# A change to a kernel

A Trainium2 kernel in raw Bass. Each change is traced through the code before it is run; then its result is given, and at the end why.

## The inputs

From the reference program:

~~~python
kernel_name = 'mk_decoder_preln_d1_seqx_r8_0a733c'
~~~

The reference program's inputs, by name, type and shape:

~~~text
x: float32 [32, 64, 512]
ctx_4096: float32 [32, 64, 512]
pos_BxS2: int32 [32, 64]
mask_BxSxS2_ik0: int32 [32, 64, 64]
L0_attn_w_q: float32 [512, 512]
L0_attn_w_k: float32 [512, 512]
L0_attn_w_v: float32 [512, 512]
L0_attn_w_o: float32 [512, 512]
L0_xattn_Wq: float32 [512, 4096]
L0_xattn_Wk: float32 [512, 1024]
L0_xattn_Wv: float32 [512, 1024]
L0_xattn_Wo: float32 [4096, 512]
L0_ffn_gate: float32 [8, 16]
L0_ffn_kernel: float32 [512, 512]
L0_ffn_bias: float32 [512]
L0_ffn_lora_A: float32 [16, 32, 512]
L0_ffn_lora_B: float32 [16, 512, 32]
L0_ffn_lora_A_shared: float32 [32, 512]
L0_ffn_lora_B_shared: float32 [512, 32]
~~~

## The kernel

This version passes the check below. Parts that the changes do not touch are left out, as marked.

~~~python
import numpy as np
import concourse.bass as bass
from concourse import mybir
F32 = mybir.dt.float32
F32R = mybir.dt.float32r
I32 = mybir.dt.int32
ALU = mybir.AluOpType
ACT = mybir.ActivationFunctionType
AX = mybir.AxisListType
P = 128
BATCH, SEQ, HIDDEN = 32, 64, 512
TOKENS = BATCH * SEQ
TILES = TOKENS // P
BLOCK = 512
NB = TOKENS // BLOCK
TPB = BLOCK // P
KC = HIDDEN // P
# ... lines 18 to 21 left out
SETS = 2
# ... lines 23 to 31 left out
def need(engine, semaphore, value):
    if not isinstance(value, int) or value > 0:
        engine.wait_ge(semaphore, value)
def exists(index, count):
    return not isinstance(index, int) or 0 <= index < count
def ds(start, size):
    return slice(start, start + size) if isinstance(start, int) else bass.ds(start, size)
def product3(nc, out, chunks, before=lambda c: None):
    last = len(chunks) - 1
    for c, (lh, ll, rh, rl) in enumerate(chunks):
        before(c)
        nc.tensor.matmul(out, lh, rh, start=(c == 0), stop=False)
        nc.tensor.matmul(out, lh, rl, start=False, stop=False)
        mm = nc.tensor.matmul(out, ll, rh, start=False, stop=(c == last))
    return mm
# ... lines 47 to 57 left out
class Memory:
    def __init__(self, nc, stack, prefix):
        self.nc, self.stack, self.prefix = nc, stack, prefix
    def sb(self, name, shape, dt=F32):
        return self.stack.enter_context(self.nc.sbuf_tensor(self.prefix + name, shape, dt))
    def ps(self, name, shape=(P, 512)):
        return self.stack.enter_context(self.nc.psum_tensor(self.prefix + name, list(shape), F32))
    def sem(self, name):
        return self.stack.enter_context(self.nc.semaphore(self.prefix + name))
class Norm:
    def __init__(self, buffers, semaphores, index):
        self.stats, self.mv, self.sd, self.rstd = buffers
        self.stat, self.var, self.root, self.norm = semaphores
        self.index = index
    def collect(self, nc, t):
        nc.vector.bn_stats(self.stats[:, ds(t, 1), :].squeeze(1) if not isinstance(t, int) else self.stats[:, t, :],
                           self.x[:, ds(t, 1), :].squeeze(1) if not isinstance(t, int) else self.x[:, t, :]).then_inc(self.stat, 1)
    def finish_vector(self, nc, dve):
        dve.wait_ge(self.stat, (self.index + 1) * TILES)
        for t in range(TILES):
            nc.vector.bn_aggr(self.mv[:, t, :], self.stats[:, t, :]).then_inc(self.var, 1)
        dve.wait_ge(self.var, self.index * (TILES + 1) + TILES)
        nc.vector.tensor_scalar(self.sd[:, :], self.mv[:, :, 1], EPS, None, ALU.add).then_inc(self.var, 1)
        dve.wait_ge(self.root, self.index + 1)
        nc.vector.reciprocal(self.rstd[:, :], self.sd[:, :]).then_inc(self.norm, 1)
        dve.wait_ge(self.norm, self.index + 1)
    def finish_scalar(self, nc, act):
        act.wait_ge(self.var, (self.index + 1) * (TILES + 1))
        nc.scalar.activation(self.sd[:, :], self.sd[:, :], ACT.Sqrt).then_inc(self.root, 1)
    def apply(self, nc, out, t):
        return nc.vector.tensor_scalar(out, self.x[:, ds(t, 1), :].squeeze(1) if not isinstance(t, int) else self.x[:, t, :],
                                       self.mv[:, ds(t, 1), 0], self.rstd[:, ds(t, 1)], ALU.subtract, ALU.mult)
def transpose_chunks(nc, out, src, ident):
# ... lines 91 to 186 stand in the diff
        ITS = G1 * NB
        BB = BLOCK // SEQ
        UNITS, UB = 2, BB // 2
        PARTS, PB = 4, BB // 4
# ... lines 191 to 194 left out
        w_hi = {w: m.sb(f"w{w}_hi", [P, KC, P], F32R) for w in "qk"}
        w_lo = {w: m.sb(f"w{w}_lo", [P, KC, P], F32R) for w in "qk"}
        wo_raw = m.sb("wo_raw", [P, HIDDEN])
        wo_hi, wo_lo = m.sb("wo_hi", [P, HIDDEN], F32R), m.sb("wo_lo", [P, HIDDEN], F32R)
        heads = m.sb("heads", [P, 2 * SETS])
        q_x = [m.sb(f"q_x{i}", [P, BB, SETS, SEQ]) for i in range(2)]
# ... lines 201 to 214 stand in the diff
        heads_in, zeroed = m.sem("heads_in"), m.sem("zeroed")
        done = {"q": m.sem("q_done"), "k": m.sem("k_done")}
        q_spread, k_spread = m.sem("q_spread"), m.sem("k_spread")
        s_done, s_max, s_shifted = m.sem("s_done"), m.sem("s_max"), m.sem("s_shifted")
        p_exp, p_sum, p_inv, p_norm, p_turned, pt_copied = (m.sem(n) for n in ("p_exp", "p_sum", "p_inv", "p_norm", "p_turned", "pt_copied"))
        v_placed, v_moved, pv_done, out_hi, out_lo, y_done, y_added = (m.sem(n) for n in ("v_placed", "v_moved", "pv_done", "out_hi", "out_lo", "y_done", "y_added"))
        block = stack.enter_context(nc.Block())
        def projection_bank(w, it):
            return ps_p[1] if w == "k" and it < 2 else ps_qk
# ... lines 224 to 227 left out
        def value_parts(it, r, j):
            g, tiles = group_of(it), slice(block_of(it) * TPB, (block_of(it) + 1) * TPB)
            src = v1[r * SEQ:(r + 1) * SEQ, tiles, g * P:(g + 1) * P].rearrange("p t (c j d) -> p t c j d", j=2, d=D1)
            dst = v_x[it % 2][j * SEQ:(j + 1) * SEQ, :, :, j * D1:(j + 1) * D1].rearrange("p (t r) c d -> p t r c d", r=2)
# ... lines 232 to 237 stand in the diff
                sp.dma_start(raw["q"][:, :, :], wq_dram[:, :, g * P:(g + 1) * P]).then_inc(raw_in["q"], 16)
                need(sp, ready["k"], g)
                sp.dma_start(raw["k"][:, :, :], wk_dram[:, :, g * P:(g + 1) * P]).then_inc(raw_in["k"], 16)
                need(sp, ready["o"], g)
                sp.dma_start(wo_raw[:, :], wo_dram[g * P:(g + 1) * P, :]).then_inc(raw_in["o"], 16)
        def split_hi(act, w, g, after, count):
            need(act, raw_in[w], (g + 1) * 16)
            need(act, after, count)
            dst, src = (wo_hi[:, :], wo_raw[:, :]) if w == "o" else (w_hi[w][:, :, :], raw[w][:, :, :])
            nc.scalar.activation(dst, src, ACT.Copy).then_inc(part_hi[w], 1)
        def split_lo(dve, w, g):
            need(dve, part_hi[w], g + 1)
            if w == "o":
                sub = nc.vector.tensor_tensor(wo_lo[:, :], wo_raw[:, :], wo_hi[:, :], ALU.subtract)
            else:
                sub = nc.vector.tensor_tensor(w_lo[w][:, :, :], raw[w][:, :, :], w_hi[w][:, :, :], ALU.subtract)
            sub.then_inc(ready[w], 1)
        @block.tensor
# ... lines 256 to 261 stand in the diff
                    need(pe, q_spread, it)
                else:
                    need(pe, k_spread, it + 1)
                tokens = slice(block_of(it) * BLOCK, (block_of(it) + 1) * BLOCK)
                product3(nc, projection_bank(w, it)[:, :], [(w_hi[w][:, c, :], w_lo[w][:, c, :], xt_hi[:, c, tokens], xt_lo[:, c, tokens])
                                           for c in range(KC)]).then_inc(done[w], 1)
            def scores(n):
                it, first = n // UNITS, n % UNITS * UB
                need(pe, q_spread, it + 1)
                need(pe, k_spread, it + 1)
                need(pe, s_shifted, n)
                for b in range(UB):
                    for r in range(ROWS):
                        rows = slice(r * SPAN, (r + 1) * SPAN)
                        mm = nc.tensor.matmul(ps_s[:, r, b * SETS * SEQ:(b + 1) * SETS * SEQ],
                                              q_x[it % 2][rows, first + b, :, :].rearrange("p e q -> p (e q)"),
                                              k_x[it % 2][rows, first + b, :, :].rearrange("p m k -> p (m k)"), start=True, stop=True)
                mm.then_inc(s_done, 1)
            def turn(j):
# ... lines 281 to 286 stand in the diff
                tr.then_inc(p_turned, 1)
            def mix(j):
                it, u = j // PARTS, j % PARTS
                need(pe, pt_copied, j + 1)
# ... lines 291 to 294 left out
                for i in range(PB):
                    b = u * PB + i
                    for c in range(HPG1 // 2):
                        r, e = c // SETS, c % SETS
                        mm = nc.tensor.matmul(ps_o[c * 2 * D1:(c + 1) * 2 * D1, b * SEQ:(b + 1) * SEQ], v_x[it % 2][:, b, c, :],
                                              pt[j % 2][:, r * PB + i, e * SEQ:(e + 1) * SEQ], start=True, stop=True)
                mm.then_inc(pv_done, 1)
            def output(it, t):
                need(pe, out_lo, it + 1)
                need(pe, ready["o"], group_of(it) + 1)
# ... lines 305 to 316 stand in the diff
                    mix(2 * n - 2)
                    mix(2 * n - 1)
                turn(2 * n)
                turn(2 * n + 1)
                if n + 2 < UNITS_ALL:
                    scores(n + 2)
                if it + 2 < ITS:
                    project("kq"[w], it + 2)
# ... lines 325 to 332 left out
        def _(act):
            def spread_q(it):
                need(act, done["q"], it + 1)
                need(act, s_done, (it - 1) * UNITS)
                for e in range(SETS):
                    c = nc.scalar.activation(q_x[it % 2][:, :, e, :], projection_bank("q", it)[:, :].rearrange("p (b q) -> p b q", q=SEQ), ACT.Copy,
                                             scale=heads[:, e:e + 1])
                c.then_inc(q_spread, 1)
            def spread_k(it):
                need(act, done["k"], it + 1)
                need(act, s_done, (it - 1) * UNITS)
                for j in range(SETS):
                    c = nc.scalar.activation(k_x[it % 2][:, :, j, :], projection_bank("k", it)[:, :].rearrange("p (b q) -> p b q", q=SEQ), ACT.Copy,
                                             scale=heads[:, SETS + j:SETS + j + 1])
                c.then_inc(k_spread, 1)
            def exponentials(n):
                need(act, s_shifted, n + 1)
                need(act, p_norm, n * 2)
                nc.scalar.activation(p[:, :, :], s[:, :, :], ACT.Exp, scale=SCALE).then_inc(p_exp, 1)
            def copy_turned(j):
                need(act, p_turned, j + 1)
                need(act, pv_done, j - 1)
# ... lines 355 to 372 stand in the diff
                if w == 0 and it > 0:
                    outputs_hi(it - 1)
                copy_turned(2 * n)
                copy_turned(2 * n + 1)
                if w == 0 and b == 1 and g > 0:
                    split_hi(act, "o", g, y_done, (it - 1) * TPB)
                if n + 2 < UNITS_ALL:
                    exponentials(n + 2)
                if it + 2 < ITS:
                    if w == 0:
                        spread_k(it + 2)
# ... lines 384 to 391 left out
        def _(dve):
            def shift(n):
                sc = ps_s.rearrange("p r (j k) -> p (r j) k", k=SEQ)
                need(dve, s_done, n + 1)
                nc.vector.tensor_reduce(mx[:, :], sc, AX.X, ALU.max).then_inc(s_max, 1)
                need(dve, s_max, n + 1)
                need(dve, p_exp, n)
                nc.vector.tensor_tensor(s[:, :, :], sc, mx[:, :].unsqueeze(2).broadcast_to([P, COLS, SEQ]),
                                        ALU.subtract).then_inc(s_shifted, 1)
# ... lines 401 to 405 left out
                nc.vector.reciprocal(inv[:, :], total[:, :]).then_inc(p_inv, 1)
            def outputs_lo(it):
                need(dve, out_hi, it + 1)
# ... lines 409 to 414 stand in the diff
            def add(it, pair):
                first = block_of(it) * TPB + 2 * pair
                need(dve, y_done, it * TPB + 2 * pair + 2)
                need(dve, y_added, it * 2 + pair)
                xs = x[:, first:first + 2, :]
                nc.vector.tensor_tensor(xs, ps_y[:, :, :], xs, ALU.add).then_inc(y_added, 1)
                if group_of(it) == G1 - 1:
# ... lines 422 to 432 stand in the diff
                it, w = n // UNITS, n % UNITS
                g, b = group_of(it), block_of(it)
                if w == 0 and it > 1:
# ... lines 436 to 456 left out
        @block.gpsimd
        def _(pool):
            def normalise_p(j):
# ... lines 460 to 462 left out
                part = p.rearrange("p (r j) k -> p r j k", r=ROWS)[:, :, h * PB * SETS:(h + 1) * PB * SETS, :]
                scale = inv.rearrange("p (r j) -> p r j", r=ROWS)[:, :, h * PB * SETS:(h + 1) * PB * SETS]
                nc.gpsimd.tensor_tensor(pn[j % 2].rearrange("p (r j) k -> p r j k", r=ROWS), part,
# ... lines 466 to 471 stand in the diff
                c.then_inc(v_placed, 1)
                pool.wait_ge(v_placed, it + 1)
            for buffer in v_x:
# ... lines 475 to 480 stand in the diff
                normalise_p(2 * n)
                normalise_p(2 * n + 1)
                if n % UNITS == 1 and n // UNITS + 1 < ITS:
                    place_values(n // UNITS + 1)
def rotate_terms(nc, ps, cos, sin, a, b):
    nc.vector.tensor_tensor(a[:, :], ps[:, :], cos, ALU.mult)
    nc.vector.tensor_tensor(b[0:HALF, :], ps[HALF:D2, :], sin[HALF:D2], ALU.mult)
    return nc.vector.tensor_tensor(b[HALF:D2, :], ps[0:HALF, :], sin[0:HALF], ALU.mult)
def keys_and_values(nc, stack_type, x, norm1, ident, x_dram, ident_dram, pos_dram, table_dram, ctx_dram, wk_dram, wv_dram,
                    k_scr, v_scr, cos_scr, sin_scr):
    with stack_type() as stack:
        m = Memory(nc, stack, "p1_")
        NKV = KVH * D2
# ... lines 494 to 498 left out
        w_hi = {w: m.sb(f"w{w}_hi", [P, KC, NKV], F32R) for w in "kv"}
# ... lines 500 to 507 left out
        ps_v = [m.ps(f"ps_v{i}") for i in range(2)]
# ... lines 509 to 519 left out
        k_done, v_done, k_terms, k_added, v_copied = (m.sem(n) for n in ("k_done", "v_done", "k_terms", "k_added", "v_copied"))
        k_stored, v_stored = [m.sem(f"k_stored{i}") for i in range(2)], [m.sem(f"v_stored{i}") for i in range(2)]
        block = stack.enter_context(nc.Block())
# ... lines 523 to 527 left out
        def _(sp):
            for c in range(KC):
                sp.dma_start(c_raw[0][:, c, :], ctx_dram[:, c, 0:BLOCK]).then_inc(c_in0[c], 16)
                sp.dma_start(raw["v"][:, c, 0:BLOCK], wv_dram[:, c, 0:BLOCK]).then_inc(v_raw_in[c], 16)
            sp.dma_start(ident[:, :], ident_dram).then_inc(id_in, 16)
            for c in range(KC):
                sp.dma_start(raw["v"][:, c, BLOCK:NKV], wv_dram[:, c, BLOCK:NKV]).then_inc(v_raw_in[KC + c], 16)
            sp.wait_ge(c_ready, KC)
            for i in range(KVH):
                sp.dma_start(raw["k"][:, :, i * D2:(i + 1) * D2], wk_dram[:, :, i * D2:(i + 1) * D2]).then_inc(k_raw_in[i // 2], 16)
# ... lines 538 to 543 left out
            def store_keys(b, i):
                need(sp, k_added, b * KVH + i + 1)
                sp.dma_start(k_scr[i, ds(b, 1), :, :].rearrange("b p n -> p (b n)"), k_out[i % 2][:, :]).then_inc(k_stored[i % 2], 16)
# ... lines 547 to 559 left out
            def load_context(b):
                need(sp, c_ready, b * KC)
                sp.wait_ge(ready["v"], NH * KC)
                sp.dma_start(c_raw[b], ctx_dram[:, :, ds(b * BLOCK, BLOCK)]).then_inc(c_in, 16)
            def body(b):
                if b + 1 < NB:
                    load_context(b + 1)
                for i in range(KVH):
                    store_keys(b, i)
                    store_values(b, i)
                    if b == 1:
                        load_tokens(KVH + i)
                    if b == 2:
                        store_tables(i)
# ... lines 574 to 579 left out
        def _(pool):
# ... lines 581 to 586 left out
            def body(b):
                for i in range(KVH):
                    n = b * KVH + i
                    need(pool, k_terms, n + 1)
                    nc.gpsimd.tensor_tensor(k_out[i % 2][:, :], k_out[i % 2][:, :], rb[i % 2][:, :], ALU.add).then_inc(k_added, 1)
            blocks(lambda: body(0), body)
        @block.scalar
        def _(act):
            def context_hi(b, c):
                nc.scalar.activation(c_hi[b % 2][:, c, :], c_raw[b][:, c, :], ACT.Copy).then_inc(c_part, 1)
            def value_weights_hi(n):
# ... lines 598 to 600 left out
                nc.scalar.activation(w_hi["v"][:, c, cols], raw["v"][:, c, cols], ACT.Copy).then_inc(part_hi["v"], 1)
            def key_weights_hi(i):
                act.wait_ge(k_raw_in[i // 2], 32)
                cols = slice(i * D2, (i + 1) * D2)
                nc.scalar.activation(w_hi["k"][:, :, cols], raw["k"][:, :, cols], ACT.Copy).then_inc(part_hi["k"], 1)
            def copy_values(b, i):
                need(act, v_done, b * KVH + i + 1)
                need(act, v_stored[i % 2], (b * (KVH // 2) + i // 2) * 16)
                nc.scalar.activation(v_out[i % 2][:, :], values_bank(b, i)[:, :], ACT.Copy).then_inc(v_copied, 1)
            def first():
# ... lines 611 to 619 left out
                for n in range(2 * NB):
                    act.wait_ge(row_turned, n + 1)
                    dst = (cos_t, sin_t)[n % 2]
                    nc.scalar.activation(dst[:, (n // 2) * BLOCK:(n // 2 + 1) * BLOCK], ps_r[n % 2][:, :], ACT.Copy).then_inc(row_copied, 1)
# ... lines 624 to 626 left out
            def body(b):
                for i in range(KVH):
                    copy_values(b, i)
                    if b + 1 < NB and i == 1:
                        need(act, c_in, (b + 1) * 16)
                        need(act, k_done, b * KVH)
                        need(act, v_done, b * KVH)
                    if b + 1 < NB and i % 2 == 1:
                        context_hi(b + 1, i // 2)
            blocks(first, body)
        @block.vector
        def _(dve):
            def context_lo(b, c):
                need(dve, c_part, b * KC + c + 1)
                nc.vector.tensor_tensor(c_lo[b % 2][:, c, :], c_raw[b][:, c, :], c_hi[b % 2][:, c, :], ALU.subtract).then_inc(c_ready, 1)
            def value_weights_lo(n):
# ... lines 643 to 645 left out
                nc.vector.tensor_tensor(w_lo["v"][:, c, cols], raw["v"][:, c, cols], w_hi["v"][:, c, cols], ALU.subtract).then_inc(ready["v"], 1)
# ... lines 647 to 669 left out
            def body(b):
                for i in range(KVH):
                    rotate(b, i)
                    if b + 1 < NB and i % 2 == 1:
                        context_lo(b + 1, i // 2)
                    if b < 3:
                        t = (b - 1) * KVH + i
                        if t % KVH == 0:
                            dve.wait_ge(x_in[t // KVH], 16 * KVH)
                        norm1.collect(nc, t)
            blocks(first, body)
        @block.tensor
        def _(pe):
# ... lines 683 to 687 left out
            def values(b, i):
                need(pe, v_copied, i - TPB + 1 if b == 0 and i < TPB + 2 else b * KVH + i - 1)
                t, h = i % TPB, i // TPB
                tile, cols = slice(t * P, (t + 1) * P), slice(h * BLOCK, (h + 1) * BLOCK)
                product3(nc, values_bank(b, i)[:, :], [(c_hi[b % 2][:, c, tile], c_lo[b % 2][:, c, tile], w_hi["v"][:, c, cols], w_lo["v"][:, c, cols])
                                                 for c in range(KC)]).then_inc(v_done, 1)
# ... lines 694 to 705 left out
            def first():
# ... lines 707 to 713 left out
                for n in range(2 * NB):
                    blk, part = n // 2, n % 2
                    need(pe, row_copied, n - 1)
                    for t in range(TPB):
                        tr = nc.tensor.transpose(ps_r[part][:, t * P:(t + 1) * P], rows[:, blk * TPB + t, part * D2:(part + 1) * D2], ident[:, :])
# ... lines 719 to 722 left out
            def body(b):
                for i in range(KVH):
                    keys(b, i, (lambda c: need(pe, c_ready, b * KC + c + 1)) if i == 0 else (lambda c: None))
                    values(b, i)
            blocks(first, body)
def cross_attention(nc, stack_type, x, norm2, norm3, xt_hi, xt_lo, cos_t, sin_t, bound, ident, mask_dram, cos_scr, sin_scr,
                    wq_dram, wo_dram, k_scr, v_scr):
    with stack_type() as stack:
        m = Memory(nc, stack, "p4_")
        SCALE = 1.0 / float(np.sqrt(np.float32(D2)))
        ITS, H = KVH * NB, HPG2
        PAIR, UT = 2, TPB // 2
        UB = UT * P // SEQ
        SETS = PAIR * UB
        HALVES = 2 * ITS
        raw = {"q": [m.sb(f"raw_q{i}", [P, HIDDEN]) for i in range(2)], "o": [m.sb(f"raw_o{i}", [P, HIDDEN]) for i in range(H)]}
        w_hi = {w: [m.sb(f"w{w}_hi{h}", [P, HIDDEN], F32R) for h in range(H)] for w in "qo"}
# ... lines 740 to 747 left out
        xn = [pn[i].rearrange("p j k -> p (j k)") for i in range(2)]
# ... lines 749 to 751 left out
        ps_s, ps_p = m.ps("ps_s"), m.ps("ps_p")
        ps_q, ps_o, ps_y = ([m.ps(f"{n}{i}") for i in range(2)] for n in ("ps_q", "ps_o", "ps_y"))
        ps_t = ps_o
        mask_in, masked, tables_in = m.sem("mask_in"), m.sem("masked"), m.sem("tables_in")
        xn_ready, transposed, all_hi, all_lo = (m.sem(n) for n in ("xn_ready", "transposed", "all_hi", "all_lo"))
# ... lines 757 to 763 left out
        pv_done, out_hi, out_lo, y_done, y_added = (m.sem(n) for n in ("pv_done", "out_hi", "out_lo", "y_done", "y_added"))
        block = stack.enter_context(nc.Block())
# ... lines 766 to 770 left out
        def _(sp):
# ... lines 772 to 808 left out
        def _(pe):
# ... lines 810 to 816 left out
            def scores(n):
# ... lines 818 to 830 left out
            def turn(n):
                need(pe, p_norm, n + 1)
                need(pe, pt_ready, n)
                for t in range(UT):
                    for pair in range(PAIR):
                        i = t * PAIR + pair
                        tr = nc.tensor.transpose(ps_p[:, i * P:(i + 1) * P],
# ... lines 838 to 864 left out
            def turn_tile(t):
                need(pe, xn_ready, t + 1)
                need(pe, all_lo, t - 1)
                transpose_chunks(nc, ps_t[t % 2], xn[t % 2], ident).then_inc(transposed, 1)
# ... lines 869 to 894 left out
        def _(act):
# ... lines 896 to 908 left out
            def exponentials(n):
                if n >= HALVES:
                    return
                need(act, s_shifted, n + 1)
                need(act, p_norm, n)
                nc.scalar.activation(p[:, :, :], s[:, :, :], ACT.Exp, scale=SCALE).then_inc(p_exp, 1)
# ... lines 915 to 958 left out
        def _(dve):
            def shift(n):
# ... lines 961 to 1007 left out
            def norm(t):
                need(dve, transposed, t - 1)
                norm2.apply(nc, xn[t % 2], t).then_inc(xn_ready, 1)
# ... lines 1011 to 1058 left out
        def _(pool):
# ... lines 1060 to 1094 left out
def lora_linear(nc, stack_type, x, norm3, ident, gate_dram, eye_dram, la_dram, lb_dram, as_dram, bs_dram, w_dram, bias_dram, out_dram):
    with stack_type() as stack:
        m = Memory(nc, stack, "p5_")
        GT = TILES // LB
        GTOK = GT * P
# ... lines 1100 to 1110 left out
        w_hi, w_lo = m.sb("w_hi", [P, KC, HIDDEN], F32R), m.sb("w_lo", [P, KC, HIDDEN], F32R)
        bias = m.sb("bias", [P, HIDDEN])
        xn = [m.sb(f"xn{u}", [P, HIDDEN]) for u in range(2)]
        t_hi = [m.sb(f"t_hi{q}", [P, KC, GTOK], F32R) for q in range(2)]
        t_lo = [m.sb(f"t_lo{q}", [P, KC, GTOK], F32R) for q in range(2)]
# ... lines 1116 to 1118 left out
        ps_t = [m.ps(f"ps_t{u}") for u in range(2)]
        ps_y = [m.ps(f"ps_y{u}") for u in range(2)]
# ... lines 1121 to 1123 left out
        zeroed, picked, w_part, w_ready = m.sem("zeroed"), m.sem("picked"), m.sem("w_part"), m.sem("w_ready")
        a_done, a_copied, bm_done, b_copied = (m.sem(n) for n in ("a_done", "a_copied", "bm_done", "b_copied"))
        shared_hi, shared_ready = m.sem("shared_hi"), m.sem("shared_ready")
        xn_ready, transposed, tile_hi, tile_lo = (m.sem(n) for n in ("xn_ready", "transposed", "tile_hi", "tile_lo"))
        bg_hi, bg_ready = m.sem("bg_hi"), m.sem("bg_ready")
        ag_hi, ag_ready, r_done, rank_hi, rank_lo = (m.sem(n) for n in ("ag_hi", "ag_ready", "r_done", "rank_hi", "rank_lo"))
        y_done, y_added, y_biased = m.sem("y_done"), m.sem("y_added"), m.sem("y_biased")
# ... lines 1131 to 1139 left out
        block = stack.enter_context(nc.Block())
        @block.sync
        def _(sp):
# ... lines 1143 to 1151 left out
            def body(n, q):
                for u in range(GT):
                    t = n * GT + u
                    need(sp, y_biased, t + 1)
                    sp.dma_start(out_dram[:, ds(t, 1), :], yb[u][:, :].unsqueeze(1)).then_inc(stored[u], 16)
# ... lines 1157 to 1160 left out
        def _(pool):
            for part in (*b_hi, *b_lo):
                nc.gpsimd.memset(part[:, :].bitcast(F32), 0.0).then_inc(zeroed, 1)
            pool.wait_ge(loads["w"], 32)
            def body(n, q):
                for u in range(GT):
                    t = n * GT + u
                    need(pool, y_added, t + 1)
                    need(pool, stored[u], n * 16)
                    nc.gpsimd.tensor_tensor(yb[u][:, :], y[u][:, :], bias[:, :], ALU.add).then_inc(y_biased, 1)
            groups(pool, body)
        @block.scalar
        def _(act):
            norm3.finish_scalar(nc, act)
            for c in range(KC):
                act.wait_ge(a_done, c + 1)
                nc.scalar.activation(a_all[:, c, :], ps_a[c % 2][:, 0:LB * RANK], ACT.Copy).then_inc(a_copied, 1)
            act.wait_ge(loads["w"], 32)
            nc.scalar.activation(w_hi[:, :, :], w_raw[:, :, :], ACT.Copy).then_inc(w_part, 1)
            act.wait_ge(zeroed, 6)
            act.wait_ge(loads["shared"], 32)
            nc.scalar.activation(a_hi[:, :, RANK:2 * RANK], as_raw[:, :, :], ACT.Copy).then_inc(shared_hi, 1)
            for q in range(2):
                nc.scalar.activation(b_hi[q][RANK:2 * RANK, :], bs_raw[RANK:2 * RANK, :], ACT.Copy).then_inc(shared_hi, 1)
            act.wait_ge(bm_done, 1)
            for b in range(NPC):
                nc.scalar.activation(b_raw[:, b, :], ps_y[0][b * RANK:(b + 1) * RANK, :], ACT.Copy).then_inc(b_copied, 1)
            def rank_parts(n):
                need(act, r_done, n + 1)
                need(act, y_done, n * GT)
                nc.scalar.activation(r_hi[:, :], ps_r[:, 0:GTOK], ACT.Copy).then_inc(rank_hi, 1)
            def body(n, q):
                for u in range(GT):
# ... lines 1194 to 1196 left out
                    nc.scalar.activation(t_hi[q][:, :, u * P:(u + 1) * P], ps_t[u][:, :].rearrange("p (c n) -> p c n", c=KC), ACT.Copy).then_inc(tile_hi, 1)
                need(act, r_done, n)
                nc.scalar.activation(a_hi[:, :, 0:RANK], a_all[:, :, ds(n * RANK, RANK)], ACT.Copy).then_inc(ag_hi, 1)
                need(act, y_done, (n - 1) * GT)
                nc.scalar.activation(b_hi[q][0:RANK, :].unsqueeze(1), b_raw[:, ds(n, 1), :], ACT.Copy).then_inc(bg_hi, 1)
# ... lines 1202 to 1208 left out
        def _(dve):
            nc.vector.memset(a_hi[:, :, :].bitcast(F32), 0.0).then_inc(zeroed, 1)
            nc.vector.memset(a_lo[:, :, :].bitcast(F32), 0.0).then_inc(zeroed, 1)
            norm3.finish_vector(nc, dve)
            def norm(t, u):
                need(dve, transposed, t - 1)
                norm3.apply(nc, xn[u][:, :], t).then_inc(xn_ready, 1)
            dve.wait_ge(loads["pick"], 16 * (NPC + 1))
            for k in range(NCH):
                nc.vector.tensor_tensor(pick[:, k, :, :], gate[:, k, :].unsqueeze(2).broadcast_to([P, LB, RANK]),
                                        eye[:, :].unsqueeze(1).broadcast_to([P, LB, RANK]), ALU.mult).then_inc(picked, 1)
            for u in range(GT):
                norm(u, u)
            dve.wait_ge(w_part, 1)
            nc.vector.tensor_tensor(w_lo[:, :, :], w_raw[:, :, :], w_hi[:, :, :], ALU.subtract).then_inc(w_ready, 1)
            dve.wait_ge(zeroed, 6)
            dve.wait_ge(shared_hi, 3)
            nc.vector.tensor_tensor(a_lo[:, :, RANK:2 * RANK], as_raw[:, :, :], a_hi[:, :, RANK:2 * RANK], ALU.subtract).then_inc(shared_ready, 1)
            for q in range(2):
                nc.vector.tensor_tensor(b_lo[q][RANK:2 * RANK, :], bs_raw[RANK:2 * RANK, :], b_hi[q][RANK:2 * RANK, :],
                                        ALU.subtract).then_inc(shared_ready, 1)
            dve.wait_ge(bm_done, LB // NPC)
            for b in range(NPC):
                nc.vector.tensor_copy(b_raw[:, NPC + b, :], ps_y[1][b * RANK:(b + 1) * RANK, :]).then_inc(b_copied, 1)
            def rank_parts(n):
                need(dve, rank_hi, n + 1)
                nc.vector.tensor_tensor(r_lo[:, :], ps_r[:, 0:GTOK], r_hi[:, :], ALU.subtract).then_inc(rank_lo, 1)
            def add(n):
                for u in range(GT):
# ... lines 1238 to 1240 left out
                    nc.vector.tensor_tensor(y[u][:, :].unsqueeze(1), ps_y[u][:, :].unsqueeze(1), x[:, ds(t, 1), :], ALU.add).then_inc(y_added, 1)
            def body(n, q):
# ... lines 1243 to 1245 left out
                for u in range(GT):
                    t = n * GT + u
                    need(dve, tile_hi, t + 1)
                    nc.vector.tensor_tensor(t_lo[q][:, :, u * P:(u + 1) * P], ps_t[u][:, :].rearrange("p (c n) -> p c n", c=KC),
                                            t_hi[q][:, :, u * P:(u + 1) * P], ALU.subtract).then_inc(tile_lo, 1)
                need(dve, ag_hi, n + 1)
                nc.vector.tensor_tensor(a_lo[:, :, 0:RANK], a_all[:, :, ds(n * RANK, RANK)], a_hi[:, :, 0:RANK], ALU.subtract).then_inc(ag_ready, 1)
                need(dve, bg_hi, n + 1)
                nc.vector.tensor_tensor(b_lo[q][0:RANK, :].unsqueeze(1), b_raw[:, ds(n, 1), :], b_hi[q][0:RANK, :].unsqueeze(1),
                                        ALU.subtract).then_inc(bg_ready, 1)
# ... lines 1256 to 1262 left out
        def _(pe):
            def turn_tile(t, u):
                need(pe, xn_ready, t + 1)
                need(pe, tile_lo, t - 1)
                transpose_chunks(nc, ps_t[u], xn[u], ident).then_inc(transposed, 1)
# ... lines 1268 to 1289 left out
            def linear(n, q):
                for u in range(GT):
# ... lines 1292 to 1303 left out
                    nc.tensor.matmul(ps_y[u][:, :], r_lo[:, tile], bh, start=False, stop=True).then_inc(y_done, 1)
            pe.wait_ge(w_ready, 1)
            pe.wait_ge(shared_ready, 3)
            pe.wait_ge(b_copied, LB)
            def body(n, q):
                if not (isinstance(n, int) and n == 0):
                    for u in range(GT):
                        turn_tile(n * GT + u, u)
                if exists(n - 1, LB):
                    linear(n - 1, 1 - q)
                ranks(n, q)
            groups(pe, body)
            linear(LB - 1, 1)
def decoder_layer(nc, stack_type, x, ctx, pos, mask, wq1, wk1, wv1, wo1, wq2, wk2, wv2, wo2, gate, wf, bias, la, lb, las, lbs,
                  ident_c, heads_c, eye_c, table_c, out):
    by_chunk = "(c p) n -> p c n"
    by_tile = "(t p) n -> p t n"
    with stack_type() as stack:
# ... lines 1322 to 1326 left out
        xs, ident = m.sb("x_sb", [P, TILES, HIDDEN]), m.sb("ident", [P, P])
        buffers = (m.sb("stats", [P, TILES, 6]), m.sb("mv", [P, TILES, 2]), m.sb("sd", [P, TILES]), m.sb("rstd", [P, TILES]))
        semaphores = tuple(m.sem("norm_" + n) for n in ("stat", "var", "root", "norm"))
        norm1, norm2, norm3 = (Norm(buffers, semaphores, i) for i in range(3))
        Norm.x = xs
        keys_and_values(nc, stack_type, xs, norm1, ident, x.rearrange(by_tile, p=P), ident_c, pos, table_c, ctx.rearrange(by_chunk, p=P),
                        wk2.rearrange(by_chunk, p=P), wv2.rearrange(by_chunk, p=P), k_scr, v_scr, cos_scr, sin_scr)
        with stack_type() as inner:
# ... lines 1335 to 1342 stand in the diff
            bound = mi.sb("bound", [P, BATCH, SEQ])
            xt_hi, xt_lo = mi.sb("xt_hi", [P, KC, TOKENS], F32R), mi.sb("xt_lo", [P, KC, TOKENS], F32R)
            cross_attention(nc, stack_type, xs, norm2, norm3, xt_hi, xt_lo, cos_t, sin_t, bound, ident,
                            mask.rearrange("(b q) k -> q b k", q=SEQ), cos_scr, sin_scr, wq2.rearrange(by_chunk, p=P), wo2, k_scr, v_scr)
        lora_linear(nc, stack_type, xs, norm3, ident, gate, eye_c, la.rearrange("(k q) n -> q k n", q=P), lb.rearrange("(k q) n -> q k n", q=P),
                    las.rearrange(by_chunk, p=P), lbs, wf.rearrange(by_chunk, p=P), bias, out.rearrange(by_tile, p=P))
# ... lines 1349 to 1353 left out
def kernel(**inputs):
# ... lines 1355 to 1358 left out
    arrays = {
# ... lines 1360 to 1371 left out
        "heads_c": np.repeat(np.tile(np.concatenate([np.repeat(np.eye(SETS, dtype=np.float32), SETS, axis=0),
# ... lines 1373 to 1389 left out
~~~

## The check

Each version is built for the chip and then run in the instruction-level simulator with its race detector on. The run must end, and the outputs must be finite and agree with the reference within bounds. A version can fail by a data race, a semaphore race, a deadlock, NaN or inf, wrong values, a read of memory that it has not written, or a refusal by the build. The simulator fills memory that was never written with NaN and refuses most reads of bytes that still belong to an earlier tile.

## Change 1, to the kernel above

~~~diff
--- before.py
+++ after.py
@@ -91,96 +91,7 @@
     for c in range(KC):
         tr = nc.tensor.transpose(out[:, c * P:(c + 1) * P], src[:, c * P:(c + 1) * P], ident[:, :])
     return tr
-def norm_and_values(nc, stack_type, norm1, xt_hi, xt_lo, v1, ident, wv_dram):
-    with stack_type() as stack:
-        m = Memory(nc, stack, "p2_")
-        wv_raw = m.sb("wv_raw", [P, KC, HIDDEN])
-        wv_hi, wv_lo = (m.sb(n, [P, KC, HIDDEN], F32R) for n in ("wv_hi", "wv_lo"))
-        xn = [m.sb(f"xn{u}", [P, HIDDEN]) for u in range(2)]
-        t_hi = [m.sb(f"t_hi{u}", [P, KC, P], F32R) for u in range(2)]
-        t_lo = [m.sb(f"t_lo{u}", [P, KC, P], F32R) for u in range(2)]
-        ps_t = [m.ps(f"ps_t{u}") for u in range(2)]
-        ps_v = [m.ps(f"ps_v{u}") for u in range(2)]
-        w_in, w_hi, w_ready = m.sem("w_in"), m.sem("w_hi"), m.sem("w_ready")
-        xn_ready, transposed = m.sem("xn_ready"), m.sem("transposed")
-        all_hi, tile_lo, all_lo = m.sem("all_hi"), m.sem("tile_lo"), m.sem("all_lo")
-        v_done, v_copied = m.sem("v_done"), m.sem("v_copied")
-        def tiles(engine, body):
-            for n in range(4):
-                body(n, n % 2)
-            with engine.Fori(2, TILES // 2 - 1) as i:
-                body(i * 2, 0)
-                body(i * 2 + 1, 1)
-            body(TILES - 2, 0)
-            body(TILES - 1, 1)
-        block = stack.enter_context(nc.Block())
-        @block.sync
-        def _(sp):
-            sp.dma_start(wv_raw[:, :, :], wv_dram).then_inc(w_in, 16)
-        @block.scalar
-        def _(act):
-            norm1.finish_scalar(nc, act)
-            def copy_values(n):
-                need(act, v_done, n + 1)
-                nc.scalar.activation(v1[:, ds(n, 1), :], ps_v[slot_of[0]][:, :].unsqueeze(1), ACT.Copy).then_inc(v_copied, 1)
-            slot_of = [0]
-            def body(n, u):
-                need(act, transposed, n + 1)
-                need(act, v_done, n - 1)
-                nc.scalar.activation(t_hi[u][:, :, :], ps_t[u][:, :].rearrange("p (c n) -> p c n", c=KC), ACT.Copy)
-                nc.scalar.activation(xt_hi[:, :, ds(n * P, P)], ps_t[u][:, :].rearrange("p (c n) -> p c n", c=KC), ACT.Copy).then_inc(all_hi, 1)
-                slot_of[0] = 1 - u
-                if isinstance(n, int) and n == 0:
-                    act.wait_ge(w_in, 16)
-                    nc.scalar.activation(wv_hi[:, :, :], wv_raw[:, :, :], ACT.Copy).then_inc(w_hi, 1)
-                if exists(n - 1, TILES):
-                    copy_values(n - 1)
-            tiles(act, body)
-            slot_of[0] = 1
-            copy_values(TILES - 1)
-        @block.vector
-        def _(dve):
-            norm1.finish_vector(nc, dve)
-            def norm(n, u):
-                need(dve, transposed, n - 1)
-                norm1.apply(nc, xn[u][:, :], n).then_inc(xn_ready, 1)
-            norm(0, 0)
-            def body(n, u):
-                if exists(n + 1, TILES):
-                    norm(n + 1, 1 - u)
-                need(dve, all_hi, n + 1)
-                need(dve, all_lo, n - 1)
-                nc.vector.tensor_tensor(t_lo[u][:, :, :], ps_t[u][:, :].rearrange("p (c n) -> p c n", c=KC),
-                                        t_hi[u][:, :, :], ALU.subtract).then_inc(tile_lo, 1)
-                if isinstance(n, int) and n == 0:
-                    dve.wait_ge(w_hi, 1)
-                    nc.vector.tensor_tensor(wv_lo[:, :, :], wv_raw[:, :, :], wv_hi[:, :, :], ALU.subtract).then_inc(w_ready, 1)
-            tiles(dve, body)
-        @block.gpsimd
-        def _(pool):
-            def body(n, u):
-                need(pool, tile_lo, n + 1)
-                nc.gpsimd.tensor_copy(xt_lo[:, :, ds(n * P, P)], t_lo[u][:, :, :]).then_inc(all_lo, 1)
-            tiles(pool, body)
-        @block.tensor
-        def _(pe):
-            def values(n, u):
-                need(pe, tile_lo, n + 1)
-                need(pe, v_copied, n - 1)
-                product3(nc, ps_v[u][:, :], [(t_hi[u][:, c, :], t_lo[u][:, c, :], wv_hi[:, c, :], wv_lo[:, c, :])
-                                             for c in range(KC)]).then_inc(v_done, 1)
-            def body(n, u):
-                need(pe, xn_ready, n + 1)
-                need(pe, tile_lo, n - 1)
-                need(pe, all_hi, n - 1)
-                transpose_chunks(nc, ps_t[u], xn[u], ident).then_inc(transposed, 1)
-                if isinstance(n, int) and n == 1:
-                    pe.wait_ge(w_ready, 1)
-                if exists(n - 1, TILES):
-                    values(n - 1, 1 - u)
-            tiles(pe, body)
-            values(TILES - 1, 1)
-def self_attention(nc, stack_type, x, norm2, xt_hi, xt_lo, v1, ident, wq_dram, wk_dram, wo_dram, heads_dram):
+def self_attention(nc, stack_type, x, norm1, norm2, xt_hi, xt_lo, v1, ident, wv_dram, wq_dram, wk_dram, wo_dram, heads_dram):
     with stack_type() as stack:
         m = Memory(nc, stack, "p3_")
         SCALE = 1.0 / float(np.sqrt(np.float32(D1)))
@@ -201,14 +112,25 @@
         k_x = [m.sb(f"k_x{i}", [P, BB, SETS, SEQ]) for i in range(2)]
         v_x = [m.sb(f"v_x{i}", [P, BB, HPG1 // 2, 2 * D1]) for i in range(2)]
         s, p = m.sb("s", [P, COLS, SEQ]), m.sb("p", [P, COLS, SEQ])
+        wv_raw_at = nc.sbuf_base
         pn = [m.sb(f"pn{i}", [P, PCOLS, SEQ]) for i in range(2)]
         pt = [m.sb(f"pt{i}", [P, ROWS * PB, P]) for i in range(2)]
+        assert nc.sbuf_base == wv_raw_at + 4 * KC * HIDDEN
+        wv_raw = nc.alloc_sbuf_tensor_at("p3_wv_raw", [P, KC, HIDDEN], F32, offset=wv_raw_at)
+        wv_hi, wv_lo = (m.sb(n, [P, KC, HIDDEN], F32R) for n in ("wv_hi", "wv_lo"))
         mx, total, inv = (m.sb(n, [P, COLS]) for n in ("mx", "total", "inv"))
+        xn_at = nc.sbuf_base
         o_hi, o_lo = m.sb("o_hi", [P, BLOCK], F32R), m.sb("o_lo", [P, BLOCK], F32R)
+        xn = [nc.alloc_sbuf_tensor_at(f"p3_xn{i}", [P, HIDDEN], F32, offset=xn_at + 4 * HIDDEN * i) for i in range(2)]
+        assert nc.sbuf_base == xn_at + 2 * 4 * HIDDEN
         ps_qk, ps_o = m.ps("ps_qk"), m.ps("ps_o")
         ps_p = [m.ps(f"ps_p{i}") for i in range(2)]
         ps_s = m.ps("ps_s", (P, ROWS, UB * SETS * SEQ))
         ps_y = m.ps("ps_y", (P, 2, HIDDEN))
+        ps_t, ps_v = [ps_y[:, i, :] for i in range(2)], [ps_o, ps_p[0]]
+        w_in, w_part, w_ready = m.sem("w_in"), m.sem("w_part"), m.sem("w_ready")
+        xn_ready, transposed, tile_hi, tile_lo = (m.sem(n) for n in ("xn_ready", "transposed", "tile_hi", "tile_lo"))
+        v_done, v_copied = m.sem("v_done"), m.sem("v_copied")
         raw_in = {w: m.sem(f"raw_in_{w}") for w in "qko"}
         part_hi = {w: m.sem(f"part_hi_{w}") for w in "qko"}
         ready = {w: m.sem(f"ready_{w}") for w in "qko"}
@@ -232,6 +154,7 @@
             return dst[:, :, r, :, :], src[:, :, :, j, :]
         @block.sync
         def _(sp):
+            sp.dma_start(wv_raw[:, :, :], wv_dram).then_inc(w_in, 16)
             sp.dma_start(heads[:, :], heads_dram).then_inc(heads_in, 16)
             for g in range(G1):
                 need(sp, ready["q"], g)
@@ -256,6 +179,7 @@
         def _(pe):
             def project(w, it):
                 need(pe, ready[w], group_of(it) + 1)
+                need(pe, tile_lo, min((it + 1) * TPB, TILES))
                 if it < 2:
                     need(pe, {"q": q_spread, "k": k_spread}[w], it)
                 elif w == "k":
@@ -281,6 +205,7 @@
                 need(pe, p_norm, j + 1)
                 need(pe, pt_copied, j - 1)
                 need(pe, k_spread, 2)
+                need(pe, v_copied, TILES)
                 for i in range(ROWS * PB):
                     tr = nc.tensor.transpose(ps_p[j % 2][:, i * P:(i + 1) * P], pn[j % 2][:, 2 * i:2 * i + 2, :].rearrange("p m k -> p (m k)"),
                                              ident[:, :])
@@ -305,12 +230,36 @@
                 need(pe, y_added, it * 2 + t // 2)
                 product3(nc, ps_y[:, t % 2, :], [(o_hi[:, t * P:(t + 1) * P], o_lo[:, t * P:(t + 1) * P],
                                                   wo_hi[:, :], wo_lo[:, :])]).then_inc(y_done, 1)
-            project("q", 0)
-            project("k", 0)
-            project("q", 1)
-            scores(0)
-            project("k", 1)
-            scores(1)
+            def turn_tile(t):
+                need(pe, xn_ready, t + 1)
+                need(pe, tile_lo, t - 1)
+                for c in range(KC):
+                    tr = nc.tensor.transpose(ps_t[t % 2][:, c * P:(c + 1) * P], xn[t % 2][:, c * P:(c + 1) * P], ident[:, :])
+                tr.then_inc(transposed, 1)
+            def values(t):
+                need(pe, tile_lo, t + 1)
+                need(pe, w_ready, 1)
+                need(pe, v_copied, t - 1)
+                tile = slice(t * P, (t + 1) * P)
+                product3(nc, ps_v[t % 2][:, :], [(xt_hi[:, c, tile], xt_lo[:, c, tile], wv_hi[:, c, :], wv_lo[:, c, :])
+                                                 for c in range(KC)]).then_inc(v_done, 1)
+            turn_tile(0)
+            for t in range(TILES):
+                if t + 1 < TILES:
+                    turn_tile(t + 1)
+                values(t)
+                if t == 8:
+                    project("q", 0)
+                if t == 9:
+                    project("k", 0)
+                if t == 10:
+                    project("q", 1)
+                if t == 11:
+                    scores(0)
+                if t == 12:
+                    project("k", 1)
+                if t == 13:
+                    scores(1)
             for n in range(UNITS_ALL):
                 it, w = n // UNITS, n % UNITS
                 if n > 0:
@@ -355,18 +304,38 @@
                 nc.scalar.activation(pt[j % 2].rearrange("p i q -> p (i q)"), ps_p[j % 2][:, :], ACT.Copy).then_inc(pt_copied, 1)
             def outputs_hi(it):
                 need(act, pv_done, (it + 1) * PARTS)
+                need(act, transposed, TILES)
                 need(act, y_done, it * TPB)
                 nc.scalar.activation(o_hi[:, :], ps_o[:, :], ACT.Copy).then_inc(out_hi, 1)
-            split_hi(act, "q", 0, done["q"], 0)
-            split_hi(act, "k", 0, done["k"], 0)
-            split_hi(act, "o", 0, y_done, 0)
-            act.wait_ge(heads_in, 16)
-            spread_q(0)
-            spread_k(0)
-            spread_q(1)
-            exponentials(0)
-            spread_k(1)
+            def tile_parts_hi(t):
+                need(act, transposed, t + 1)
+                nc.scalar.activation(xt_hi[:, :, t * P:(t + 1) * P], ps_t[t % 2].rearrange("p (c n) -> p c n", c=KC), ACT.Copy).then_inc(tile_hi, 1)
+            def copy_values(t):
+                need(act, v_done, t + 1)
+                nc.scalar.activation(v1[:, t, :], ps_v[t % 2][:, :], ACT.Copy).then_inc(v_copied, 1)
+            norm1.finish_scalar(nc, act)
+            for t in range(TILES):
+                tile_parts_hi(t)
+                if t == 0:
+                    act.wait_ge(w_in, 16)
+                    nc.scalar.activation(wv_hi[:, :, :], wv_raw[:, :, :], ACT.Copy).then_inc(w_part, 1)
+                else:
+                    copy_values(t - 1)
+                if 2 <= t < 5:
+                    split_hi(act, "qko"[t - 2], 0, done["q"], 0)
+                if t == 9:
+                    act.wait_ge(heads_in, 16)
+                    spread_q(0)
+                if t == 11:
+                    spread_k(0)
+                if t == 12:
+                    spread_q(1)
+                if t == 14:
+                    exponentials(0)
+                    spread_k(1)
+            copy_values(TILES - 1)
             exponentials(1)
+            need(act, w_ready, 1)
             for n in range(UNITS_ALL):
                 it, w = n // UNITS, n % UNITS
                 g, b = group_of(it), block_of(it)
@@ -409,6 +378,7 @@
                 nc.vector.tensor_tensor(o_lo[:, :], ps_o[:, :], o_hi[:, :], ALU.subtract).then_inc(out_lo, 1)
             def move_values(it):
                 need(dve, pv_done, (it - 1) * PARTS)
+                need(dve, v_copied, min((it + 1) * TPB, TILES))
                 for r in range(2):
                     c = nc.vector.tensor_copy(*value_parts(it, r, 1 - r))
                 c.then_inc(v_moved, 1)
@@ -422,11 +392,29 @@
                     need(dve, y_added, it * 2 + pair + 1)
                     for t in range(2):
                         norm2.collect(nc, first + t)
-            for w in "qko":
-                split_lo(dve, w, 0)
-            dve.wait_ge(zeroed, 2)
-            move_values(0)
-            shift(0)
+            def normalise_tile(t):
+                need(dve, transposed, t - 1)
+                norm1.apply(nc, xn[t % 2][:, :], t).then_inc(xn_ready, 1)
+            def tile_parts_lo(t):
+                need(dve, tile_hi, t + 1)
+                nc.vector.tensor_tensor(xt_lo[:, :, t * P:(t + 1) * P], ps_t[t % 2].rearrange("p (c n) -> p c n", c=KC),
+                                        xt_hi[:, :, t * P:(t + 1) * P], ALU.subtract).then_inc(tile_lo, 1)
+            norm1.finish_vector(nc, dve)
+            normalise_tile(0)
+            for t in range(TILES):
+                if t + 1 < TILES:
+                    normalise_tile(t + 1)
+                tile_parts_lo(t)
+                if t == 0:
+                    dve.wait_ge(w_part, 1)
+                    nc.vector.tensor_tensor(wv_lo[:, :, :], wv_raw[:, :, :], wv_hi[:, :, :], ALU.subtract).then_inc(w_ready, 1)
+                if 2 <= t < 5:
+                    split_lo(dve, "qko"[t - 2], 0)
+                if t == 6:
+                    dve.wait_ge(zeroed, 2)
+                    move_values(0)
+                if t == 13:
+                    shift(0)
             shift(1)
             invert(0)
             for n in range(UNITS_ALL):
@@ -466,6 +454,7 @@
                                         scale.unsqueeze(3).broadcast_to([P, ROWS, PB * SETS, SEQ]), ALU.mult).then_inc(p_norm, 1)
             def place_values(it):
                 need(pool, pv_done, (it - 1) * PARTS)
+                need(pool, v_copied, min((it + 1) * TPB, TILES))
                 need(pool, p_norm, it * PARTS)
                 for r in range(2):
                     c = nc.gpsimd.tensor_copy(*value_parts(it, r, r))
@@ -475,6 +464,7 @@
                 nc.gpsimd.memset(buffer[:, :, :, :], 0.0).then_inc(zeroed, 1)
             pool.wait_ge(zeroed, 2)
             place_values(0)
+            need(pool, w_ready, 1)
             normalise_p(0)
             normalise_p(1)
             for n in range(1, UNITS_ALL):
@@ -1335,8 +1325,7 @@
             mi = Memory(nc, inner, "a_")
             xt_hi, xt_lo = mi.sb("xt_hi", [P, KC, TOKENS], F32R), mi.sb("xt_lo", [P, KC, TOKENS], F32R)
             v1 = mi.sb("v1", [P, TILES, HIDDEN])
-            norm_and_values(nc, stack_type, norm1, xt_hi, xt_lo, v1, ident, wv1.rearrange(by_chunk, p=P))
-            self_attention(nc, stack_type, xs, norm2, xt_hi, xt_lo, v1, ident, wq1.rearrange(by_chunk, p=P), wk1.rearrange(by_chunk, p=P), wo1, heads_c)
+            self_attention(nc, stack_type, xs, norm1, norm2, xt_hi, xt_lo, v1, ident, wv1.rearrange(by_chunk, p=P), wq1.rearrange(by_chunk, p=P), wk1.rearrange(by_chunk, p=P), wo1, heads_c)
         with stack_type() as inner:
             mi = Memory(nc, inner, "b_")
             cos_t, sin_t = mi.sb("cos_t", [P, TOKENS]), mi.sb("sin_t", [P, TOKENS])
~~~

### Trace

1. Hunks in order.
- `norm_and_values` and its block are deleted; `self_attention` gains `norm1` and `wv_dram`.
- Allocation: `wv_raw` is laid over `pn`/`pt`, `xn` over `o_hi`/`o_lo`; `wv_hi`/`wv_lo` are new; `ps_t` is the two halves of `ps_y`, `ps_v` is `[ps_o, ps_p[0]]`; nine new semaphores.
- Sync: the `wv_raw` load comes first.
- PE: `project` waits `tile_lo`, `turn` waits `v_copied`; `turn_tile`/`values` form a 16-trip loop with projections at t=8, 9, 10, 12 and scores at 11, 13.
- ACT: `outputs_hi` waits `transposed`; new tile loop with splits, spreads and `exponentials(0)`; then a `w_ready` wait.
- DVE: `move_values` waits `v_copied`; new tile loop.
- Pool: `place_values` waits `v_copied`; a `w_ready` wait comes before `normalise_p(0)`.
- The caller is updated.

2. Overlay sizes. The loop `range(ROWS * PB)` fills a 512-column bank by 128s, so ROWS*PB = 4 and, with PB=2, ROWS=2. Each `pt` is 4*128*4 = 2048 B. `turn` indexes `pn` to 2*3+2 = 8, giving 8*64*4 = 2048 B. Two of each make 8192 = 4*4*512, so the first assert holds. `o_hi` and `o_lo` are 2048 B each and match two `xn`. The second assert holds whether or not the placed allocation moves the base, since both end at the same byte.

3. Space, in bytes. Outer: xs 32768, ident 512, stats 384, mv 128, sd and rstd 128, which is 33920. `xt_hi`, `xt_lo` and `v1` add 98304, making 132224. In p3: `raw` q/k 4096 (shape inferred from its use), w_hi and w_lo 8192, wo_raw/hi/lo 6144, heads 16, q_x 8192, k_x 8192, v_x 8192, s and p 8192, pn and pt 8192, wv_hi/wv_lo 16384, mx/total/inv 192, o_hi/o_lo 4096: 80080. The total is 212304. The Trainium skill's SBUF page leaves about 208 KiB, or about 212,800, so about 500 bytes remain. It fits, provided the left-out lines allocate only `raw`.

4. PSUM. ps_qk 1, ps_o 1, ps_p 2, ps_s 2, ps_y 2 make eight banks. Each half of `ps_y` is 512 fp32, one whole bank, so `ps_t[0]` and `ps_t[1]` never share one.

5. Does `turn_tile` overwrite a bank still being read? It waits `tile_lo >= t-1`, so tile t-2 is finished by DVE. DVE's `tile_parts_lo` waited `tile_hi`, so ACT is finished too. ACT and DVE read the same half in sequence for the same reason. Tile t+1 goes to the other bank. `normalise_tile(t)` waits `transposed >= t-1`, which frees `xn[t%2]`.

6. `values(t)` waits `tile_lo >= t+1`, which implies both parts of `xt` for that tile, and `w_ready`, which implies `wv_hi` and `wv_lo`. `v_copied >= t-1` frees `ps_v[t%2]`. Operands are F32R on both sides, written as F32R by ACT and DVE. The subtract has one PSUM input only.

7. Deadlock, first trips. PE: turn 0, turn 1, values 0. ACT t=0: hi(0), waits `w_in`, writes `wv_hi`. DVE: finish, tiles 0 and 1 normalised, lo(0), then `w_part` and `wv_lo`. values(0) runs; ACT t=1 needs transposed 2 (already issued) and v_done 1. At t=2 ACT does hi(2), copy 1, split q; values(1) needs only tile_lo 2, while DVE's `split_lo` comes after lo(2). Nothing waits backward.

8. Middle. DVE t=6 waits `zeroed` 2 and v_copied 4, given by ACT t=4. ACT t=9 `spread_q(0)` needs done q 1, issued at PE t=8, after turn(9) and values(8). PE t=10 `project("q", 1)` needs q_spread 1 and tile_lo 8: present. Before it, values(10) needs tile_lo 11, from ACT hi(10), which follows spread_q(0) and needs transposed 11 from PE t=9: no cycle. scores(0) at t=11 needs k_spread 1 from ACT t=11, which needs done k 1 (PE t=9) and v_done 11 (values(10), PE t=10). project k 1 at t=12 finds k_spread 1.

9. Is scores(1) at t=13 circular? It waits s_shifted 1, from DVE t=13 after lo(13). That needs tile_hi 14: ACT t=13 needs transposed 14 (PE t=12). ACT t=12's `spread_q(1)` needs done q 2 (PE t=10). `shift(0)` needs s_done 1. All precede scores(1). ACT t=14 needs transposed 15, issued before scores(1); `exponentials(0)` needs s_shifted 1, and `spread_k(1)` needs done k 2 from PE t=12.

10. Last trips. values(15) needs tile_lo 16 (ACT hi(15), transposed 16 from PE t=14) and v_copied 14 (ACT t=14). ACT then runs `copy_values(15)` and `exponentials(1)`, which waits s_shifted 2 and p_norm 2. DVE `shift(1)` has s_done 2 and p_exp 1; `invert(0)` follows, and Pool's two normalisations do not depend on exponentials(1). It closes.

11. Does anything write a reused bank too early? `turn` waits v_copied 16 before `ps_p[0]`, and k_spread 2 before `ps_p[1]`. `mix` follows on PE, so `ps_o` is drained. `output` writes `ps_y` after PE itself waited tile_lo 16 in values(15). `projection_bank` gives k of it 0 and 1 `ps_p[1]`, never a value bank.

12. SBUF overlays. Pool writes `pn` only after `need(pool, w_ready, 1)`, which follows DVE's last read of `wv_raw` and, through `w_part`, ACT's. ACT writes `pt` after the same wait. `o_hi` is written after transposed 16, the last read of `xn`; `o_lo` follows `out_hi`. The fence between p1's last transfers and these buffers lies in left-out lines and the block exit; nothing printed contradicts it.

13. `v1`: both value movers wait `min((it+1)*TPB, TILES)` copies, enough for tiles up to block it for it<4, and 16 afterwards. `project` uses the same count on `tile_lo`. DVE's reads of `v1` tiles 0..3 touch no tile that ACT is still writing. In `xt_hi`, ACT's write of tile t+1 and the reads of tile t are disjoint columns.

14. Norm state. `finish_vector` keeps its waits, so `mv` and `rstd` are complete before `apply`. `add` writes `x` only after y_done, far behind the last normalisation; `norm2.collect` writes `stats`, which `apply` does not read.

15. Weighing: no fault found. The riskiest accesses are `pn` and `pt` over `wv_raw`, closed by the two `w_ready` waits, and scores(1) inside the loop, closed by step 9. The residual risk is the space margin of about 500 bytes and the left-out lines. The forecast is a pass.

Verdict before the run: it passes the check (chance of passing: 85 in 100).

### Result

The version passed the check. It also gave the right result on a Trainium2 chip.

## Why change 1 passed

A near version deadlocked:

~~~text
DeadlockException: Deadlock detected!
simulate(): machine quiescent with 8 timeline(s) still parked — deadlock:
  The program has branches, so an instruction said to be still to come may never run.
  Core 0: PL is stuck at I-5726 (EventSemaphore, just before kernel.py:460): p3_v_copied (Sem152) is 16 and must be >= 20. Everything found on this core that adds to it has run; ACT I-4520 (Activation, kernel.py:315) is the last in program order.
  Core 0: DVE is stuck at I-5235 (TensorCopy, kernel.py:383): p3_v_copied (Sem152) is 16 and must be >= 20. Everything found on this core that adds to it has run; ACT I-4520 (Activation, kernel.py:315) is the last in program order.
[cut]
~~~

From that version to this one:

~~~diff
--- before.py
+++ after.py
@@ -379,5 +379,5 @@
             def move_values(it):
                 need(dve, pv_done, (it - 1) * PARTS)
-                need(dve, v_copied, (it + 1) * TPB)
+                need(dve, v_copied, min((it + 1) * TPB, TILES))
                 for r in range(2):
                     c = nc.vector.tensor_copy(*value_parts(it, r, 1 - r))
@@ -455,5 +455,5 @@
             def place_values(it):
                 need(pool, pv_done, (it - 1) * PARTS)
-                need(pool, v_copied, (it + 1) * TPB)
+                need(pool, v_copied, min((it + 1) * TPB, TILES))
                 need(pool, p_norm, it * PARTS)
                 for r in range(2):
~~~

The riskiest place is a wait inside code that runs for every group, on a counter that is filled only once. `copy_values` raises `v_copied` inside `for t in range(TILES)` plus one closing call: 16 increments in all. `move_values` and `place_values` are called for later `it` as well, because every group of heads passes over the same tokens again. A wait of `(it + 1) * TPB` gives 4, 8, 12, 16 for `it` 0 to 3 and 20 for `it` 4, which nothing can reach. `min((it + 1) * TPB, TILES)` stops at 16.

The near version has the bare product in both functions. Its message shows exactly that: PL and DVE each stuck, "p3_v_copied (Sem152) is 16 and must be >= 20", and everything that adds to it has run. The rule that a wait above a semaphore's final total never ends comes from the code's count and the message.

The other real risk is the reuse of `pn` and `pt` for `wv_raw`. `need(pool, w_ready, 1)` and `need(act, w_ready, 1)` put the new writes after `wv_raw`'s last read, since `w_ready` follows `w_part`.

The trace in hindsight. The forecast was right. Step 13 decided it: it notes `min((it+1)*TPB, TILES)` gives "16 afterwards", the very cap whose absence hangs the near version, though the step treats it as a check on the data and does not name the hang. Steps 7 to 10 close the order of the tile loop; step 12 closes the overlays. Recounted: nine semaphores, eight banks, 8192 and 4096 overlay bytes, 212304 bytes in total. Step 3 rested on an inferred `raw`, step 10 on `normalise_p` and `invert` waits that are left out, step 12 on the unseen boundary to the earlier phase, step 13 on the unprinted `block_of`. The pass settles, for the simulator, that the space fits and these waits end; the chip run gave the right result too.

To carry over. When a one-time producer loop is merged into a phase whose consumers run once per group, compare the largest wait value over all iterations with the total number of increments, and cap it there.
